# A change to a kernel

A Trainium2 kernel in raw Bass. Each change is traced through the code before it is run; then its result is given, and at the end why.

## The kernel

This version passes the check below. Parts that the changes do not touch are left out, as marked.

~~~python
from contextlib import ExitStack
import concourse.bass as bass
from concourse import mybir
from concourse.alu_op_type import AluOpType as ALU
P = 128
F32 = mybir.dt.float32
BF16 = mybir.dt.bfloat16
I32 = mybir.dt.int32
U32 = mybir.dt.uint32
ACT = mybir.ActivationFunctionType
AX_X = mybir.AxisListType.X
LN_EPS = 1e-5
def adaln_moe_kernel(nc, x, ids, w1, b1, w2, b2, gamma, beta, router_w,
                     expert_gate, expert_up, expert_down, shared_gate, shared_up, shared_down, out):
    B, S, H = x.shape
    L, _, A = w1.shape
    E, _, FF = expert_gate.shape
    K2 = FF // P
    T = B * S
    assert S == P and H == P and K2 == 2
    GROUPS = 2
    GB = B // GROUPS
    OVER = (T - P) // P
    TILES = E + OVER
    NO, RES = H, H + 1
    ROW = 2 * H + 1
    SEGMENTS = [(0, 3), (3, 6), (6, B)]
    NO_TOKEN = 4 * T
    slots = nc.dram_tensor("slots", (TILES * P, ROW), F32, kind="Internal").ap()
    out_rows = out.rearrange("b s h -> (b s) h")
    with ExitStack() as ctx:
        def sb(name, shape, dt=F32):
            return ctx.enter_context(nc.sbuf_tensor(name, shape, dt))
        def sem(name):
            return ctx.enter_context(nc.semaphore(name))
        bank = [ctx.enter_context(nc.psum_tensor(f"bank{i}", [P, 512], F32)) for i in range(8)]
        ident = sb("ident", [P, P])
        tri = sb("tri", [P, P], BF16)
        ones = sb("ones", [P, P], BF16)
        rev = sb("rev", [P, E])
        before = sb("before", [E, E], BF16)
        behind = sb("behind", [1, E], BF16)
        thresholds = sb("thresholds", [E, OVER])
        bounds = sb("bounds", [1, OVER, E - 1])
        warm = sb("warm", [P, P], BF16)
        lang_no = sb("lang_no", [P, 1])
        empty_row = sb("empty_row", [P, ROW])
        x_tok = sb("x_tok", [P, B, H])
# ... lines 49 to 52 left out
        gamma_rows = sb("gamma_rows", [L, H])
        beta_rows = sb("beta_rows", [L, H])
        rw_rows = sb("rw_rows", [E, H])
        gu_sh = sb("gu_sh", [P, 2, FF])
        down_sh = sb("down_sh", [P, K2, H])
        gu_ex = sb("gu_ex", [P, E, 2 * FF])
        down_ex = sb("down_ex", [P, E, K2, H])
        lang_hot = sb("lang_hot", [L, B])
        params = sb("params", [P, 3 * B + E])
# ... lines 62 to 77 left out
        hot = sb("hot", [P, B, E], BF16)
        over_k = sb("over_k", [E, OVER])
        over_n = sb("over_n", [E, 1], BF16)
        base = sb("base", [P, B])
# ... lines 82 to 87 left out
        slot = sb("slot", [P, B], U32)
        past = sb("past", [1, OVER, E - 1])
        over_ex_f = sb("over_ex_f", [1, OVER])
        over_ex = sb("over_ex", [1, OVER], I32)
        rows = sb("rows", [P, B, ROW])
        sg = sb("sg", [P, 2, 512])
        hs = sb("hs", [P, K2, T])
        slot_rows = sb("slot_rows", [P, TILES, ROW])
        exT = sb("exT", [P, 2, P])
        eg = sb("eg", [P, 2, FF])
        eh = sb("eh", [P, 3, FF])
        ehT = sb("ehT", [P, 2, K2, P])
        y = sb("y", [P, 4, H])
        x_in = [sem(f"x_in{i}") for i in range(2)]
        ids_in, b1_in, w1_in, w2_in, par_in = sem("ids_in"), sem("b1_in"), sem("w1_in"), sem("w2_in"), sem("par_in")
        sh_in, gu_in, down_in = sem("sh_in"), sem("gu_in"), sem("down_in")
        pool_const, dve_const = sem("pool_const"), sem("dve_const")
        lang_hot_done, params_ps, params_done = sem("lang_hot_done"), sem("params_ps"), sem("params_done")
# ... lines 106 to 111 left out
        route, hot_done, pos_ps, pos_read = sem("route"), sem("hot_done"), sem("pos_ps"), sem("pos_read")
        count_ps, over_n_done, shift_ps, warm_set = sem("count_ps"), sem("over_n_done"), sem("shift_ps"), sem("warm_set")
        slot_done, over_ex_done = sem("slot_done"), sem("over_ex_done")
        n_ps, scaled = sem("n_ps"), sem("scaled")
        fill, rows_out = sem("fill"), sem("rows_out")
        sg_ps, su_ps, sg_done, hs_done = sem("sg_ps"), sem("su_ps"), sem("sg_done"), sem("hs_done")
        sd_ps, r_done = sem("sd_ps"), sem("r_done")
        PIECES = [(0, 2), (2, 5), (5, 9), (9, TILES)]
        slot_in = [sem(f"slot_in{i}") for i in range(len(PIECES))]
        exT_ps, exT_done, gu_ps, eg_done = sem("exT_ps"), sem("exT_done"), sem("gu_ps"), sem("eg_done")
        eh_done, ehT_ps, ehT_done = sem("eh_done"), sem("ehT_ps"), sem("ehT_done")
        y_ps, y_done = sem("y_ps"), sem("y_done")
        y_out = [sem(f"y_out{i}") for i in range(4)]
        def piece_of(j):
            return next(i for i, (a, b) in enumerate(PIECES) if a <= j < b)
        EX_X, EX_GU, EX_H, EX_Y = (2, 5), (0, 1), (4, 7), (3, 6)
        SH_BANKS = [(4, 7), (0, 1)]
        def h_place(b):
            bk = bank[(2, 3, 6, 7)[2 * (b // GB) + b % 2]]
            at = (b % GB) // 2
            return bk[0:A, at * S:(at + 1) * S]
        def load_numbers(engine, row, n, high):
            values = []
            for i in range(0, n, 4):
                regs = [engine.alloc_register(f"{row.name}_{k}") for k in range(i, min(i + 4, n))]
                engine.reg_load(regs, row[0:1, i:i + len(regs)])
                values += [engine.snap(r, min_val=0, max_val=high) for r in regs]
            return values
        block = ctx.enter_context(nc.Block())
        @block.sync
        def _(sp):
            xr = x.rearrange("b s h -> s b h")
            sp.dma_start(x_tok[:, 0:GB, :], xr[:, 0:GB, :]).then_inc(x_in[0], 16)
            sp.dma_start(ids_sb[:], ids.rearrange("(a b) -> a b", a=1).to_broadcast([L, B])).then_inc(ids_in, 16)
            sp.dma_start(x_tok[:, GB:B, :], xr[:, GB:B, :]).then_inc(x_in[1], 16)
            sp.dma_start(b1_rows[:], b1).then_inc(b1_in, 16)
            sp.dma_start(w2_all[0:A, :, :], w2.rearrange("l a h -> a l h")).then_inc(w2_in, 16)
            sp.dma_start(w2_all[A:A + 1, :, :], b2.rearrange("(a l) h -> a l h", a=1)).then_inc(w2_in, 16)
            sp.dma_start(gamma_rows[:], gamma).then_inc(par_in, 16)
            sp.dma_start(beta_rows[:], beta).then_inc(par_in, 16)
            sp.dma_start(rw_rows[:], router_w).then_inc(par_in, 16)
            sp.dma_start(gu_sh[:, 0, :], shared_gate).then_inc(sh_in, 16)
            sp.dma_start(gu_sh[:, 1, :], shared_up).then_inc(sh_in, 16)
            sp.dma_start(down_sh[:], shared_down.rearrange("(k p) h -> p k h", p=P)).then_inc(sh_in, 16)
            sp.wait_ge(dve_const, 3)
            sp.dma_start(slots.rearrange("(j p) w -> p j w", p=P),
                         empty_row[:].unsqueeze(1).to_broadcast([P, TILES, ROW])).then_inc(fill, 16)
            sp.dma_start(gu_ex[:, :, 0:FF], expert_gate.rearrange("e d f -> d e f")).then_inc(gu_in, 16)
            sp.dma_start(gu_ex[:, :, FF:2 * FF], expert_up.rearrange("e d f -> d e f")).then_inc(gu_in, 16)
            sp.dma_start(down_ex[:], expert_down.rearrange("e (k p) h -> p e k h", p=P)).then_inc(down_in, 16)
            sp.wait_ge(rows_out, 16 * B)
            for i, (a, b) in enumerate(PIECES):
                sp.dma_start(slot_rows[:, a:b, :], slots[a * P:b * P, :].rearrange("(j p) w -> p j w", p=P)
                             ).then_inc(slot_in[i], 16)
        @block.gpsimd
        def _(pool):
            nc.gpsimd.memset(ident[:], 0.0).then_inc(pool_const, 1)
            pool.wait_ge(pool_const, 1)
            nc.gpsimd.affine_select(out=ident[:], in_=ident[:], compare_op=ALU.not_equal, fill=1.0, base=0,
                                    pattern=[[-1, P]], channel_multiplier=1).then_inc(pool_const, 1)
            nc.gpsimd.iota(lang_no[:], [[0, 1]], base=0, channel_multiplier=1,
                           allow_small_or_imprecise_dtypes=True).then_inc(pool_const, 1)
            pool.wait_ge(ids_in, 16)
            lang = load_numbers(nc.gpsimd, ids_sb, B, L - 1)
            pool.wait_ge(w1_in, 16)
            for b in range(0, B, 2):
                nc.gpsimd.tensor_copy(w1_sel[:, b:b + 1, :], w1_all[:, bass.ds(lang[b], 1), :]).then_inc(w1_even, 1)
            nc.gpsimd.memset(tri[:], 1.0).then_inc(pool_const, 1)
            nc.gpsimd.memset(before[:], float(P)).then_inc(pool_const, 1)
            pool.wait_ge(pool_const, 5)
            nc.gpsimd.affine_select(out=tri[:], in_=tri[:], compare_op=ALU.is_gt, fill=0.0, base=0,
                                    pattern=[[1, P]], channel_multiplier=-1).then_inc(pool_const, 1)
            nc.gpsimd.affine_select(out=before[:], in_=before[:], compare_op=ALU.is_gt, fill=0.0, base=0,
                                    pattern=[[1, E]], channel_multiplier=-1).then_inc(pool_const, 1)
            nc.gpsimd.iota(rev[:], [[-1, E]], base=E, channel_multiplier=0,
                           allow_small_or_imprecise_dtypes=True).then_inc(pool_const, 1)
            nc.gpsimd.iota(behind[:], [[-P, E]], base=P * (E - 1), channel_multiplier=0,
                           allow_small_or_imprecise_dtypes=True).then_inc(pool_const, 1)
            nc.gpsimd.iota(thresholds[:], [[P, OVER]], base=P, channel_multiplier=0,
                           allow_small_or_imprecise_dtypes=True).then_inc(pool_const, 1)
            nc.gpsimd.iota(bounds[:], [[P, OVER], [-P, E - 1]], base=P * (E - 2), channel_multiplier=0,
                           allow_small_or_imprecise_dtypes=True).then_inc(pool_const, 1)
            nc.gpsimd.iota(rows[:, :, NO].bitcast(I32), [[P, B]], base=0, channel_multiplier=1).then_inc(pool_const, 1)
            pool.wait_ge(pool_const, 12)
            pool.wait_ge(fill, 16)
            pool.wait_ge(slot_done, 1)
            for b in range(B):
                pool.wait_ge(scaled, b + 1)
                pool.wait_ge(r_done, b + 1)
                nc.gpsimd.indirect_dma_start(
                    out=slots, out_offset=bass.IndirectOffsetOnAxis(ap=slot[:, b:b + 1], axis=0),
                    in_=rows[:, b, :], in_offset=None).then_inc(rows_out, 16)
            for j in range(TILES):
                pool.wait_ge(slot_in[piece_of(j)], 16)
                pool.wait_ge(y_done, j + 1)
                nc.gpsimd.indirect_dma_start(
                    out=out_rows,
                    out_offset=bass.IndirectOffsetOnAxis(ap=slot_rows[:, j, NO:NO + 1].bitcast(U32), axis=0),
                    in_=y[:, j % 4, :], in_offset=None, bounds_check=T - 1, oob_is_err=False,
                ).then_inc(y_out[j % 4], 16)
            for i in range(4):
                pool.wait_ge(y_out[i], 16 * len(range(i, TILES, 4)))
        @block.tensor
        def _(pe):
            def keep_warm(n, blocks=4):
                for _ in range(n):
                    nc.tensor.matmul(bank[7][:, 0:blocks * P], warm[:], warm[:].unsqueeze(1).to_broadcast([P, blocks, P]),
                                     start=True, stop=True)
            pe.wait_ge(warm_set, 1)
            keep_warm(8)
            pe.wait_ge(pool_const, 2)
            for g in range(GROUPS):
                pe.wait_ge(x_in[g], 16)
# ... lines 225 to 242 left out
            for g in range(GROUPS):
# ... lines 244 to 246 left out
                for b in range(g * GB, (g + 1) * GB):
                    pe.wait_ge(hT_odd if b % 2 else hT_even, b // 2 + 1)
                    last = nc.tensor.matmul(bank[4 + g][:, (b % GB) * H:(b % GB + 1) * H], hT[:, b, :],
                                            w2_all[:, bass.ds(lang[b], 1), :], start=False, stop=(b % GB == GB - 1),
                                            skip_group_check=True)
                last.then_inc(v_ps, 1)
            pe.wait_ge(par_in, 48)
            pe.wait_ge(params_done, 1)
            nc.tensor.matmul(bank[0][:, 0:B], gamma_rows[:], lang_hot[:], start=True, stop=True)
            nc.tensor.matmul(bank[0][:, B:2 * B], beta_rows[:], lang_hot[:], start=True, stop=True)
            nc.tensor.transpose(bank[0][:, 3 * B:3 * B + E], rw_rows[:], ident[0:E, 0:E]).then_inc(params_ps, 1)
            keep_warm(8)
            pe.wait_ge(params_done, 2)
            def turn_z(b, at):
                pe.wait_ge(z_done, b + 1)
                return nc.tensor.transpose(at, z[:, b, :], ident[:])
            def router(g):
                for b in range(g * GB, (g + 1) * GB):
                    if b in (4, 5):
                        pe.wait_ge(nT_dve, b - 3)
                    else:
                        pe.wait_ge(nT_act, b + 1 if b < 4 else b - 1)
                    last = nc.tensor.matmul(bank[2][:, b * E:(b + 1) * E], nT[:, b, :], params[:, 3 * B:3 * B + E],
                                            start=True, stop=True)
                return last
            def shared_up(i, u):
                (a, b), k = SEGMENTS[i // K2], i % K2
                if i >= 2:
                    pe.wait_ge(hs_done, i - 1)
                nc.tensor.matmul(bank[SH_BANKS[k][u]][:, 0:(b - a) * S], gu_sh[:, u, k * P:(k + 1) * P],
                                 nT[:, a:b, :], start=True, stop=True).then_inc(su_ps if u else sg_ps, 1)
            def shared_down(s):
                pe.wait_ge(hs_done, K2 * (s + 1))
                pe.wait_ge(scaled, B)
                for b in range(*SEGMENTS[s]):
                    if b >= 2:
                        pe.wait_ge(r_done, b - 1)
                    for k in range(K2):
                        last = nc.tensor.matmul(bank[(3, 6)[b % 2]][:, 0:H], hs[:, k, b * S:(b + 1) * S],
                                                down_sh[:, k, :], start=(k == 0), stop=(k == K2 - 1))
                    last.then_inc(sd_ps, 1)
            for b in range(GB):
                keep_warm(1, 2)
                last = turn_z(b, bank[0][:, b * S:(b + 1) * S])
            last.then_inc(zT_ps, 1)
            for b in (4, 5):
                keep_warm(1, 2)
                last = turn_z(b, bank[1][:, (b - 4) * S:(b - 3) * S])
            last.then_inc(zT_ps, 1)
            keep_warm(2)
            pe.wait_ge(sh_in, 48)
# ... lines 298 to 305 left out
            for g in range(GROUPS):
                for b in range(g * GB, (g + 1) * GB):
                    last = nc.tensor.transpose(bank[3 + 3 * g][:, (b % GB) * H:(b % GB + 1) * H], nT[:, b, :], ident[:])
                last.then_inc(n_ps, 1)
            pe.wait_ge(pool_const, 12)
            pe.wait_ge(dve_const, 4)
            pe.wait_ge(hot_done, 1)
            for b in range(B):
                last = nc.tensor.matmul(bank[5][0:E, E:E + 1], hot[:, b, :], ones[:, 0:1], start=(b == 0), stop=(b == B - 1))
            last.then_inc(count_ps, 1)
            nc.tensor.matmul(bank[2][:, 0:B * E], tri[:], hot[:], start=True, stop=False, skip_group_check=True)
            for b in range(B - 1):
                last = nc.tensor.matmul(bank[2][:, (b + 1) * E:B * E], ones[:],
                                        hot[:, b:b + 1, :].to_broadcast([P, B - 1 - b, E]),
                                        start=False, stop=(b == B - 2), skip_group_check=True)
            last.then_inc(pos_ps, 1)
            shared_up(1, 0)
            pe.wait_ge(over_n_done, 1)
            nc.tensor.matmul(bank[5][:, 0:E], ones[0:1, :], behind[:], start=True, stop=False)
            nc.tensor.matmul(bank[5][:, 0:E], over_n[:].to_broadcast([E, P]), before[:],
                             start=False, stop=True).then_inc(shift_ps, 1)
            shared_up(1, 1)
            for s in range(len(SEGMENTS)):
                if s + 1 < len(SEGMENTS):
                    shared_up(K2 * (s + 1), 0)
                shared_down(s)
                if s + 1 < len(SEGMENTS):
                    shared_up(K2 * (s + 1), 1)
                    shared_up(K2 * (s + 1) + 1, 0)
                    shared_up(K2 * (s + 1) + 1, 1)
            def turn_x(j):
                pe.wait_ge(slot_in[piece_of(j)], 16)
                if j >= 2:
                    pe.wait_ge(exT_done, j - 1)
                nc.tensor.transpose(bank[EX_X[j % 2]][:, 0:P], slot_rows[:, j, 0:H], ident[:]).then_inc(exT_ps, 1)
            def gate_up(j):
                pe.wait_ge(exT_done, j + 1)
                if j >= 2:
                    pe.wait_ge(eh_done, j - 1)
                if j < E:
                    for i in range(2 * K2):
                        last = nc.tensor.matmul(bank[EX_GU[j % 2]][:, i * P:(i + 1) * P],
                                                gu_ex[:, j, i * P:(i + 1) * P], exT[:, j % 2, :], start=True, stop=True)
                else:
                    last = nc.tensor.matmul(bank[EX_GU[j % 2]][:], exT[:, j % 2, :], gu_ex[:, bass.ds(expert[j], 1), :],
                                            start=True, stop=True)
                last.then_inc(gu_ps, 1)
            def turn_h(j):
                o = j - E
                pe.wait_ge(eh_done, j + 1)
                if o >= 2:
                    pe.wait_ge(ehT_done, o - 1)
                for k in range(K2):
                    last = nc.tensor.transpose(bank[EX_H[j % 2]][:, k * P:(k + 1) * P], eh[:, j % 3, k * P:(k + 1) * P],
                                               ident[:])
                last.then_inc(ehT_ps, 1)
            def down(j):
                if j < E:
                    pe.wait_ge(eh_done, j + 1)
                else:
                    pe.wait_ge(ehT_done, j - E + 1)
                if j >= 2:
                    pe.wait_ge(y_done, j - 1)
                for k in range(K2):
                    hidden = eh[:, j % 3, k * P:(k + 1) * P] if j < E else ehT[:, j % 2, k, :]
                    last = nc.tensor.matmul(bank[EX_Y[j % 2]][:, 0:H], hidden, down_ex[:, bass.ds(expert[j], 1), k, :],
                                            start=(k == 0), stop=(k == K2 - 1))
                last.then_inc(y_ps, 1)
            expert = list(range(E))
            pe.wait_ge(over_ex_done, 1)
            expert += load_numbers(nc.tensor, over_ex, OVER, E - 1)
            keep_warm(26)
            turn_x(0)
            pe.wait_ge(gu_in, 32)
            pe.wait_ge(down_in, 16)
            pe.wait_ge(r_done, B)
            for j in range(TILES + 2):
                if j + 1 < TILES:
                    turn_x(j + 1)
                if j < TILES:
                    gate_up(j)
                if 2 <= j:
                    down(j - 2)
                if E <= j - 1 < TILES:
                    turn_h(j - 1)
        @block.scalar
        def _(act):
            act.dma_start(w1_all[:], w1.rearrange("l h a -> h l a")).then_inc(w1_in, 16)
            act.wait_ge(warm_set, 2)
            nc.scalar.activation(std[:, 0:1], eps[:], ACT.Sqrt)
            for g in range(GROUPS):
                act.wait_ge(xT_ps, g + 1)
                nc.scalar.activation(xT[:, g * GB:(g + 1) * GB, :], bank[g][:], ACT.Copy).then_inc(xT_done, 1)
            act.wait_ge(params_done, 1)
            for g in range(GROUPS):
                act.wait_ge(hT_ps, 2 * g + 1)
# ... lines 402 to 416 left out
            def gate_silu(i):
                n = (SEGMENTS[i // K2][1] - SEGMENTS[i // K2][0]) * S
                act.wait_ge(sg_ps, i + 1)
                if i >= 2:
                    act.wait_ge(hs_done, i - 1)
                nc.scalar.activation(sg[:, i % 2, 0:n], bank[SH_BANKS[i % K2][0]][:, 0:n], ACT.Silu).then_inc(sg_done, 1)
            def scale_rows(b):
                act.wait_ge(n_ps, b // GB + 1)
                nc.scalar.activation(rows[:, b, 0:H], bank[3 + 3 * (b // GB)][:, (b % GB) * H:(b % GB + 1) * H],
                                     ACT.Copy, scale=score[:, b:b + 1]).then_inc(scaled, 1)
            gate_silu(0)
            act.wait_ge(top_done, 1)
            nc.scalar.activation(half_tanh[:], top[:], ACT.Tanh, scale=0.5).then_inc(tanh_done, 1)
            act.wait_ge(score_done, 1)
            for b in range(GB):
                scale_rows(b)
            gate_silu(1)
            for b in range(GB, B):
                scale_rows(b)
            for i in range(2, K2 * len(SEGMENTS)):
                gate_silu(i)
            def x_evacuate(j):
                act.wait_ge(exT_ps, j + 1)
                if j >= 2:
                    act.wait_ge(gu_ps, j - 1)
                nc.scalar.activation(exT[:, j % 2, :], bank[EX_X[j % 2]][:, 0:P], ACT.Copy).then_inc(exT_done, 1)
            x_evacuate(0)
            for j in range(TILES):
                if j + 1 < TILES:
                    x_evacuate(j + 1)
                act.wait_ge(gu_ps, j + 1)
                if j >= 2:
                    act.wait_ge(eh_done, j - 1)
                nc.scalar.activation(eg[:, j % 2, :], bank[EX_GU[j % 2]][:, 0:FF], ACT.Silu).then_inc(eg_done, 1)
        @block.vector
        def _(dve):
            nc.vector.memset(warm[:], 0.0).then_inc(warm_set, 1)
# ... lines 454 to 456 left out
            dve.wait_ge(dve_const, 2)
            nc.vector.memset(empty_row[:, NO:NO + 1].bitcast(I32), NO_TOKEN).then_inc(dve_const, 1)
            nc.vector.memset(ones[:], 1.0).then_inc(dve_const, 1)
            dve.wait_ge(ids_in, 16)
            dve.wait_ge(pool_const, 3)
# ... lines 462 to 474 left out
            def statistics(g):
                dve.wait_ge(v_ps, g + 1)
                for b in range(g * GB, (g + 1) * GB):
                    nc.vector.bn_stats(stats[:, b, :], bank[4 + g][:, (b % GB) * H:(b % GB + 1) * H]
                                       ).then_inc(stats_done, 1)
                for b in range(g * GB, (g + 1) * GB):
                    dve.wait_ge(stats_done, b + 1)
                    nc.vector.bn_aggr(mv[:, b, :], stats[:, b, :]).then_inc(mv_done, 1)
            def normalize(g):
                dve.wait_ge(std_done, g + 1)
                nc.vector.reciprocal(rstd[:, g * GB:(g + 1) * GB], std[:, g * GB:(g + 1) * GB]).then_inc(rstd_done, 1)
                dve.wait_ge(rstd_done, g + 1)
                for b in range(g * GB, (g + 1) * GB):
                    nc.vector.tensor_scalar(z[:, b, :], bank[4 + g][:, (b % GB) * H:(b % GB + 1) * H],
                                            mv[:, b, 0:1], rstd[:, b:b + 1], ALU.subtract, ALU.mult).then_inc(z_done, 1)
            statistics(0)
            dve.wait_ge(params_ps, 2)
            nc.vector.tensor_copy(params[:, 0:2 * B], bank[0][:, 0:2 * B])
            nc.vector.tensor_copy(params[:, 3 * B:3 * B + E], bank[0][:, 3 * B:3 * B + E]).then_inc(params_done, 1)
            statistics(1)
            normalize(0)
            normalize(1)
            dve.wait_ge(params_done, 2)
            dve.wait_ge(zT_ps, 2)
            for b in (4, 5):
# ... lines 500 to 502 left out
            def shared_hidden(i):
                (a, b), k = SEGMENTS[i // K2], i % K2
                dve.wait_ge(sg_done, i + 1)
                dve.wait_ge(su_ps, i + 1)
                nc.vector.tensor_tensor(hs[:, k, a * S:b * S], sg[:, i % 2, 0:(b - a) * S],
                                        bank[SH_BANKS[k][1]][:, 0:(b - a) * S], ALU.mult).then_inc(hs_done, 1)
            def residual(s):
                for b in range(*SEGMENTS[s]):
                    dve.wait_ge(sd_ps, b + 1)
                    nc.vector.tensor_tensor(rows[:, b, RES:RES + H], bank[(3, 6)[b % 2]][:, 0:H], x_tok[:, b, :], ALU.add
                                            ).then_inc(r_done, 1)
            dve.wait_ge(logits_ps, 1)
            dve.wait_ge(pool_const, 12)
            logits = bank[2][:, 0:B * E].rearrange("p (b e) -> p b e", b=B)
            nc.vector.tensor_reduce(top[:], logits, AX_X, ALU.max).then_inc(top_done, 1)
# ... lines 518 to 523 left out
            dve.wait_ge(tanh_done, 1)
            nc.vector.tensor_scalar(score[:], half_tanh[:], 0.5, 0.5, ALU.mult, ALU.add).then_inc(score_done, 1)
            dve.wait_ge(route, 2)
            nc.vector.tensor_reduce(first[:], ranked[:], AX_X, ALU.max).then_inc(route, 1)
            dve.wait_ge(route, 3)
            nc.vector.tensor_tensor(hot[:], ranked[:], first[:].unsqueeze(2).to_broadcast([P, B, E]),
                                    ALU.is_equal).then_inc(hot_done, 1)
            nc.vector.tensor_scalar(base[:], first[:], -float(P), float(P * E), ALU.mult, ALU.add).then_inc(route, 1)
            shared_hidden(0)
            dve.wait_ge(count_ps, 1)
            nc.vector.tensor_scalar(over_k[:], thresholds[:], bank[5][0:E, E:E + 1], None, ALU.is_lt, ALU.add,
                                    accum_out=over_n[:]).then_inc(over_n_done, 1)
            dve.wait_ge(pos_ps, 1)
            dve.wait_ge(hot_done, 1)
            before_me = bank[2][:, 0:B * E].rearrange("p (b e) -> p b e", b=B)
            nc.vector.tensor_tensor(place_hot[:], before_me, hot[:], ALU.mult).then_inc(pos_read, 1)
            dve.wait_ge(pos_read, 1)
            nc.vector.tensor_reduce(place[:], place_hot[:], AX_X, ALU.add).then_inc(route, 1)
            dve.wait_ge(route, 5)
            nc.vector.tensor_tensor(slot_fix[:], place[:], base[:], ALU.add).then_inc(route, 1)
            dve.wait_ge(shift_ps, 1)
            nc.vector.tensor_tensor(shift_hot[:], hot[:], bank[5][:, 0:E].unsqueeze(1).to_broadcast([P, B, E]),
# ... lines 546 to 557 left out
            dve.wait_ge(route, 10)
            nc.vector.tensor_reduce(over_ex_f[:], past[:], AX_X, ALU.add).then_inc(route, 1)
            dve.wait_ge(route, 11)
            nc.vector.tensor_copy(over_ex[:], over_ex_f[:]).then_inc(over_ex_done, 1)
            for s in range(1, len(SEGMENTS)):
                for k in range(K2):
                    shared_hidden(s * K2 + k)
                residual(s)
            def gated(j):
                dve.wait_ge(eg_done, j + 1)
                if j >= 3:
                    if j - 3 < E:
                        dve.wait_ge(y_ps, j - 2)
                    else:
                        dve.wait_ge(ehT_ps, j - 3 - E + 1)
                nc.vector.tensor_tensor(eh[:, j % 3, :], eg[:, j % 2, :], bank[EX_GU[j % 2]][:, FF:2 * FF],
                                        ALU.mult).then_inc(eh_done, 1)
            def finish(j):
                dve.wait_ge(y_ps, j + 1)
                dve.wait_ge(slot_in[piece_of(j)], 16)
                if j >= 4:
                    dve.wait_ge(y_out[j % 4], 16 * (j // 4))
                nc.vector.tensor_tensor(y[:, j % 4, :], bank[EX_Y[j % 2]][:, 0:H], slot_rows[:, j, RES:RES + H],
                                        ALU.add).then_inc(y_done, 1)
            def h_evacuate(j):
                dve.wait_ge(ehT_ps, j - E + 1)
                if j - E >= 2:
                    dve.wait_ge(y_ps, j - 1)
                nc.vector.tensor_copy(ehT[:, j % 2, :, :], bank[EX_H[j % 2]][:, 0:FF]).then_inc(ehT_done, 1)
            for j in range(TILES + 2):
                if j >= 2:
                    finish(j - 2)
                if j < TILES:
                    gated(j)
                if E <= j - 1 < TILES:
                    h_evacuate(j - 1)
_INS = ["x", "itok_B_0_8", "L0_cond_W1", "L0_cond_b1", "L0_cond_W2", "L0_cond_b2", "L0_cond_gamma", "L0_cond_beta",
        "L0_ffn_router_w", "L0_ffn_expert_gate", "L0_ffn_expert_up", "L0_ffn_expert_down",
        "L0_ffn_shared_gate", "L0_ffn_shared_up", "L0_ffn_shared_down"]
def kernel(**inputs):
# ... lines 598 to 603 left out
    for name in _INS:
        a = _np.ascontiguousarray(inputs[name])
        arrays[f"in_{name}_dram"] = a
        args.append(nc.dram_tensor(f"in_{name}_dram", a.shape, _mybir.dt.from_np(a.dtype), kind="ExternalInput").ap())
    out = nc.dram_tensor("out_dram", inputs["x"].shape, _mybir.dt.float32, kind="ExternalOutput").ap()
# ... lines 609 to 612 left out
~~~

## The check

Each version is built for the chip and then run in the instruction-level simulator with its race detector on. The run must end, and the outputs must be finite and agree with the reference within bounds. A version can fail by a data race, a semaphore race, a deadlock, NaN or inf, wrong values, a read of memory that it has not written, or a refusal by the build. The simulator fills memory that was never written with NaN and refuses most reads of bytes that still belong to an earlier tile.

## Change 1, to the kernel above

~~~diff
--- before.py
+++ after.py
@@ -22,6 +22,8 @@
     GB = B // GROUPS
     OVER = (T - P) // P
     TILES = E + OVER
+    RARE = 4
+    COUNT = 2 * E
     NO, RES = H, H + 1
     ROW = 2 * H + 1
     SEGMENTS = [(0, 3), (3, 6), (6, B)]
@@ -38,8 +40,8 @@
         tri = sb("tri", [P, P], BF16)
         ones = sb("ones", [P, P], BF16)
         rev = sb("rev", [P, E])
-        before = sb("before", [E, E], BF16)
-        behind = sb("behind", [1, E], BF16)
+        before = sb("before", [E, E + 1], BF16)
+        behind = sb("behind", [1, E + 1], BF16)
         thresholds = sb("thresholds", [E, OVER])
         bounds = sb("bounds", [1, OVER, E - 1])
         warm = sb("warm", [P, P], BF16)
@@ -88,6 +90,7 @@
         slot = sb("slot", [P, B], U32)
         past = sb("past", [1, OVER, E - 1])
         over_ex_f = sb("over_ex_f", [1, OVER])
+        over_size = sb("over_size", [1, 1], I32)
         over_ex = sb("over_ex", [1, OVER], I32)
         rows = sb("rows", [P, B, ROW])
         sg = sb("sg", [P, 2, 512])
@@ -97,7 +100,7 @@
         eg = sb("eg", [P, 2, FF])
         eh = sb("eh", [P, 3, FF])
         ehT = sb("ehT", [P, 2, K2, P])
-        y = sb("y", [P, 4, H])
+        y = sb("y", [P, TILES, H])
         x_in = [sem(f"x_in{i}") for i in range(2)]
         ids_in, b1_in, w1_in, w2_in, par_in = sem("ids_in"), sem("b1_in"), sem("w1_in"), sem("w2_in"), sem("par_in")
         sh_in, gu_in, down_in = sem("sh_in"), sem("gu_in"), sem("down_in")
@@ -116,12 +119,21 @@
         fill, rows_out = sem("fill"), sem("rows_out")
         sg_ps, su_ps, sg_done, hs_done = sem("sg_ps"), sem("su_ps"), sem("sg_done"), sem("hs_done")
         sd_ps, r_done = sem("sd_ps"), sem("r_done")
-        PIECES = [(0, 2), (2, 5), (5, 9), (9, TILES)]
+        PIECES = [(E, E + 2), (E + 2, E + RARE), (0, 3), (3, E), (E + RARE, TILES)]
         slot_in = [sem(f"slot_in{i}") for i in range(len(PIECES))]
-        exT_ps, exT_done, gu_ps, eg_done = sem("exT_ps"), sem("exT_done"), sem("gu_ps"), sem("eg_done")
-        eh_done, ehT_ps, ehT_done = sem("eh_done"), sem("ehT_ps"), sem("ehT_done")
-        y_ps, y_done = sem("y_ps"), sem("y_done")
-        y_out = [sem(f"y_out{i}") for i in range(4)]
+        class Run:
+            def __init__(self, name, tiles):
+                self.tiles = tiles
+                self.n = len(tiles)
+                self.over = sum(t >= E for t in tiles)
+                for step in ("exT_ps", "exT_done", "gu_ps", "eg_done", "eh_done", "ehT_ps", "ehT_done",
+                             "y_ps", "y_done", "y_out"):
+                    self.__dict__[step] = sem(f"{name}_{step}")
+        rare = Run("rare", list(range(E + RARE, TILES)))
+        main = Run("main", list(range(E, E + RARE)) + list(range(E)))
+        def rare_in_use(engine):
+            engine.wait_ge(over_ex_done, 2)
+            return engine.value_load(over_size[0:1, 0:1], min_val=-P, max_val=P * (OVER - 1)) > P * (RARE - 1)
         def piece_of(j):
             return next(i for i, (a, b) in enumerate(PIECES) if a <= j < b)
         EX_X, EX_GU, EX_H, EX_Y = (2, 5), (0, 1), (4, 7), (3, 6)
@@ -182,10 +194,10 @@
             nc.gpsimd.affine_select(out=tri[:], in_=tri[:], compare_op=ALU.is_gt, fill=0.0, base=0,
                                     pattern=[[1, P]], channel_multiplier=-1).then_inc(pool_const, 1)
             nc.gpsimd.affine_select(out=before[:], in_=before[:], compare_op=ALU.is_gt, fill=0.0, base=0,
-                                    pattern=[[1, E]], channel_multiplier=-1).then_inc(pool_const, 1)
+                                    pattern=[[1, E + 1]], channel_multiplier=-1).then_inc(pool_const, 1)
             nc.gpsimd.iota(rev[:], [[-1, E]], base=E, channel_multiplier=0,
                            allow_small_or_imprecise_dtypes=True).then_inc(pool_const, 1)
-            nc.gpsimd.iota(behind[:], [[-P, E]], base=P * (E - 1), channel_multiplier=0,
+            nc.gpsimd.iota(behind[:], [[-P, E + 1]], base=P * (E - 1), channel_multiplier=0,
                            allow_small_or_imprecise_dtypes=True).then_inc(pool_const, 1)
             nc.gpsimd.iota(thresholds[:], [[P, OVER]], base=P, channel_multiplier=0,
                            allow_small_or_imprecise_dtypes=True).then_inc(pool_const, 1)
@@ -201,16 +213,20 @@
                 nc.gpsimd.indirect_dma_start(
                     out=slots, out_offset=bass.IndirectOffsetOnAxis(ap=slot[:, b:b + 1], axis=0),
                     in_=rows[:, b, :], in_offset=None).then_inc(rows_out, 16)
-            for j in range(TILES):
-                pool.wait_ge(slot_in[piece_of(j)], 16)
-                pool.wait_ge(y_done, j + 1)
-                nc.gpsimd.indirect_dma_start(
-                    out=out_rows,
-                    out_offset=bass.IndirectOffsetOnAxis(ap=slot_rows[:, j, NO:NO + 1].bitcast(U32), axis=0),
-                    in_=y[:, j % 4, :], in_offset=None, bounds_check=T - 1, oob_is_err=False,
-                ).then_inc(y_out[j % 4], 16)
-            for i in range(4):
-                pool.wait_ge(y_out[i], 16 * len(range(i, TILES, 4)))
+            def tiles_out(run):
+                for i, tile in enumerate(run.tiles):
+                    pool.wait_ge(slot_in[piece_of(tile)], 16)
+                    pool.wait_ge(run.y_done, i + 1)
+                    nc.gpsimd.indirect_dma_start(
+                        out=out_rows,
+                        out_offset=bass.IndirectOffsetOnAxis(ap=slot_rows[:, tile, NO:NO + 1].bitcast(U32), axis=0),
+                        in_=y[:, tile, :], in_offset=None, bounds_check=T - 1, oob_is_err=False,
+                    ).then_inc(run.y_out, 16)
+                pool.wait_ge(run.y_out, 16 * run.n)
+            with nc.gpsimd.If(rare_in_use(nc.gpsimd)):
+                tiles_out(rare)
+            tiles_out(main)
+            pool.wait_ge(slot_in[-1], 16)
         @block.tensor
         def _(pe):
             def keep_warm(n, blocks=4):
@@ -252,11 +268,10 @@
                 last.then_inc(v_ps, 1)
             pe.wait_ge(par_in, 48)
             pe.wait_ge(params_done, 1)
-            nc.tensor.matmul(bank[0][:, 0:B], gamma_rows[:], lang_hot[:], start=True, stop=True)
-            nc.tensor.matmul(bank[0][:, B:2 * B], beta_rows[:], lang_hot[:], start=True, stop=True)
-            nc.tensor.transpose(bank[0][:, 3 * B:3 * B + E], rw_rows[:], ident[0:E, 0:E]).then_inc(params_ps, 1)
+            nc.tensor.matmul(bank[1][:, 0:B], gamma_rows[:], lang_hot[:], start=True, stop=True)
+            nc.tensor.matmul(bank[1][:, B:2 * B], beta_rows[:], lang_hot[:], start=True, stop=True)
+            nc.tensor.transpose(bank[1][:, 3 * B:3 * B + E], rw_rows[:], ident[0:E, 0:E]).then_inc(params_ps, 1)
             keep_warm(8)
-            pe.wait_ge(params_done, 2)
             def turn_z(b, at):
                 pe.wait_ge(z_done, b + 1)
                 return nc.tensor.transpose(at, z[:, b, :], ident[:])
@@ -277,18 +292,20 @@
                                  nT[:, a:b, :], start=True, stop=True).then_inc(su_ps if u else sg_ps, 1)
             def shared_down(s):
                 pe.wait_ge(hs_done, K2 * (s + 1))
-                pe.wait_ge(scaled, B)
+                pe.wait_ge(scaled, GB)
+                pe.wait_ge(pos_read, 1)
                 for b in range(*SEGMENTS[s]):
                     if b >= 2:
                         pe.wait_ge(r_done, b - 1)
                     for k in range(K2):
-                        last = nc.tensor.matmul(bank[(3, 6)[b % 2]][:, 0:H], hs[:, k, b * S:(b + 1) * S],
+                        last = nc.tensor.matmul(bank[(3, 2)[b % 2]][:, 0:H], hs[:, k, b * S:(b + 1) * S],
                                                 down_sh[:, k, :], start=(k == 0), stop=(k == K2 - 1))
                     last.then_inc(sd_ps, 1)
             for b in range(GB):
                 keep_warm(1, 2)
                 last = turn_z(b, bank[0][:, b * S:(b + 1) * S])
             last.then_inc(zT_ps, 1)
+            pe.wait_ge(params_done, 2)
             for b in (4, 5):
                 keep_warm(1, 2)
                 last = turn_z(b, bank[1][:, (b - 4) * S:(b - 3) * S])
@@ -311,7 +328,7 @@
             pe.wait_ge(dve_const, 4)
             pe.wait_ge(hot_done, 1)
             for b in range(B):
-                last = nc.tensor.matmul(bank[5][0:E, E:E + 1], hot[:, b, :], ones[:, 0:1], start=(b == 0), stop=(b == B - 1))
+                last = nc.tensor.matmul(bank[5][0:E, COUNT:COUNT + 1], hot[:, b, :], ones[:, 0:1], start=(b == 0), stop=(b == B - 1))
             last.then_inc(count_ps, 1)
             nc.tensor.matmul(bank[2][:, 0:B * E], tri[:], hot[:], start=True, stop=False, skip_group_check=True)
             for b in range(B - 1):
@@ -321,73 +338,79 @@
             last.then_inc(pos_ps, 1)
             shared_up(1, 0)
             pe.wait_ge(over_n_done, 1)
-            nc.tensor.matmul(bank[5][:, 0:E], ones[0:1, :], behind[:], start=True, stop=False)
-            nc.tensor.matmul(bank[5][:, 0:E], over_n[:].to_broadcast([E, P]), before[:],
+            nc.tensor.matmul(bank[5][:, 0:E + 1], ones[0:1, :], behind[:], start=True, stop=False)
+            nc.tensor.matmul(bank[5][:, 0:E + 1], over_n[:].to_broadcast([E, P]), before[:],
                              start=False, stop=True).then_inc(shift_ps, 1)
             shared_up(1, 1)
             for s in range(len(SEGMENTS)):
                 if s + 1 < len(SEGMENTS):
                     shared_up(K2 * (s + 1), 0)
+                    shared_up(K2 * (s + 1), 1)
                 shared_down(s)
                 if s + 1 < len(SEGMENTS):
-                    shared_up(K2 * (s + 1), 1)
                     shared_up(K2 * (s + 1) + 1, 0)
                     shared_up(K2 * (s + 1) + 1, 1)
-            def turn_x(j):
-                pe.wait_ge(slot_in[piece_of(j)], 16)
-                if j >= 2:
-                    pe.wait_ge(exT_done, j - 1)
-                nc.tensor.transpose(bank[EX_X[j % 2]][:, 0:P], slot_rows[:, j, 0:H], ident[:]).then_inc(exT_ps, 1)
-            def gate_up(j):
-                pe.wait_ge(exT_done, j + 1)
-                if j >= 2:
-                    pe.wait_ge(eh_done, j - 1)
-                if j < E:
-                    for i in range(2 * K2):
-                        last = nc.tensor.matmul(bank[EX_GU[j % 2]][:, i * P:(i + 1) * P],
-                                                gu_ex[:, j, i * P:(i + 1) * P], exT[:, j % 2, :], start=True, stop=True)
-                else:
-                    last = nc.tensor.matmul(bank[EX_GU[j % 2]][:], exT[:, j % 2, :], gu_ex[:, bass.ds(expert[j], 1), :],
-                                            start=True, stop=True)
-                last.then_inc(gu_ps, 1)
-            def turn_h(j):
-                o = j - E
-                pe.wait_ge(eh_done, j + 1)
-                if o >= 2:
-                    pe.wait_ge(ehT_done, o - 1)
-                for k in range(K2):
-                    last = nc.tensor.transpose(bank[EX_H[j % 2]][:, k * P:(k + 1) * P], eh[:, j % 3, k * P:(k + 1) * P],
-                                               ident[:])
-                last.then_inc(ehT_ps, 1)
-            def down(j):
-                if j < E:
-                    pe.wait_ge(eh_done, j + 1)
-                else:
-                    pe.wait_ge(ehT_done, j - E + 1)
-                if j >= 2:
-                    pe.wait_ge(y_done, j - 1)
-                for k in range(K2):
-                    hidden = eh[:, j % 3, k * P:(k + 1) * P] if j < E else ehT[:, j % 2, k, :]
-                    last = nc.tensor.matmul(bank[EX_Y[j % 2]][:, 0:H], hidden, down_ex[:, bass.ds(expert[j], 1), k, :],
-                                            start=(k == 0), stop=(k == K2 - 1))
-                last.then_inc(y_ps, 1)
-            expert = list(range(E))
+            def expert_tiles(run, expert):
+                def turn_x(i):
+                    pe.wait_ge(slot_in[piece_of(run.tiles[i])], 16)
+                    if i >= 2:
+                        pe.wait_ge(run.exT_done, i - 1)
+                    nc.tensor.transpose(bank[EX_X[i % 2]][:, 0:P], slot_rows[:, run.tiles[i], 0:H], ident[:]
+                                        ).then_inc(run.exT_ps, 1)
+                def gate_up(i):
+                    pe.wait_ge(run.exT_done, i + 1)
+                    if i >= 2:
+                        pe.wait_ge(run.eh_done, i - 1)
+                    if i < run.over:
+                        last = nc.tensor.matmul(bank[EX_GU[i % 2]][:], exT[:, i % 2, :],
+                                                gu_ex[:, bass.ds(expert[i], 1), :], start=True, stop=True)
+                    else:
+                        for k in range(2 * K2):
+                            last = nc.tensor.matmul(bank[EX_GU[i % 2]][:, k * P:(k + 1) * P],
+                                                    gu_ex[:, expert[i], k * P:(k + 1) * P], exT[:, i % 2, :],
+                                                    start=True, stop=True)
+                    last.then_inc(run.gu_ps, 1)
+                def turn_h(i):
+                    pe.wait_ge(run.eh_done, i + 1)
+                    if i >= 2:
+                        pe.wait_ge(run.ehT_done, i - 1)
+                    for k in range(K2):
+                        last = nc.tensor.transpose(bank[EX_H[i % 2]][:, k * P:(k + 1) * P],
+                                                   eh[:, i % 3, k * P:(k + 1) * P], ident[:])
+                    last.then_inc(run.ehT_ps, 1)
+                def down(i):
+                    if i < run.over:
+                        pe.wait_ge(run.ehT_done, i + 1)
+                    else:
+                        pe.wait_ge(run.eh_done, i + 1)
+                    if i >= 2:
+                        pe.wait_ge(run.y_done, i - 1)
+                    for k in range(K2):
+                        hidden = ehT[:, i % 2, k, :] if i < run.over else eh[:, i % 3, k * P:(k + 1) * P]
+                        last = nc.tensor.matmul(bank[EX_Y[i % 2]][:, 0:H], hidden,
+                                                down_ex[:, bass.ds(expert[i], 1), k, :],
+                                                start=(k == 0), stop=(k == K2 - 1))
+                    last.then_inc(run.y_ps, 1)
+                turn_x(0)
+                for i in range(run.n + 2):
+                    if i + 1 < run.n:
+                        turn_x(i + 1)
+                    if i < run.n:
+                        gate_up(i)
+                    if i >= 2:
+                        down(i - 2)
+                    if 1 <= i <= run.over:
+                        turn_h(i - 1)
             pe.wait_ge(over_ex_done, 1)
-            expert += load_numbers(nc.tensor, over_ex, OVER, E - 1)
-            keep_warm(26)
-            turn_x(0)
+            expert = load_numbers(nc.tensor, over_ex, OVER, E - 1)
+            pe.wait_ge(r_done, B)
             pe.wait_ge(gu_in, 32)
             pe.wait_ge(down_in, 16)
-            pe.wait_ge(r_done, B)
-            for j in range(TILES + 2):
-                if j + 1 < TILES:
-                    turn_x(j + 1)
-                if j < TILES:
-                    gate_up(j)
-                if 2 <= j:
-                    down(j - 2)
-                if E <= j - 1 < TILES:
-                    turn_h(j - 1)
+            with nc.tensor.If(rare_in_use(nc.tensor)):
+                expert_tiles(rare, expert[RARE:])
+                pe.wait_ge(rare.y_done, rare.n)
+            keep_warm(26)
+            expert_tiles(main, expert[:RARE] + list(range(E)))
         @block.scalar
         def _(act):
             act.dma_start(w1_all[:], w1.rearrange("l h a -> h l a")).then_inc(w1_in, 16)
@@ -435,19 +458,24 @@
                 scale_rows(b)
             for i in range(2, K2 * len(SEGMENTS)):
                 gate_silu(i)
-            def x_evacuate(j):
-                act.wait_ge(exT_ps, j + 1)
-                if j >= 2:
-                    act.wait_ge(gu_ps, j - 1)
-                nc.scalar.activation(exT[:, j % 2, :], bank[EX_X[j % 2]][:, 0:P], ACT.Copy).then_inc(exT_done, 1)
-            x_evacuate(0)
-            for j in range(TILES):
-                if j + 1 < TILES:
-                    x_evacuate(j + 1)
-                act.wait_ge(gu_ps, j + 1)
-                if j >= 2:
-                    act.wait_ge(eh_done, j - 1)
-                nc.scalar.activation(eg[:, j % 2, :], bank[EX_GU[j % 2]][:, 0:FF], ACT.Silu).then_inc(eg_done, 1)
+            def expert_tiles(run):
+                def x_evacuate(i):
+                    act.wait_ge(run.exT_ps, i + 1)
+                    if i >= 2:
+                        act.wait_ge(run.gu_ps, i - 1)
+                    nc.scalar.activation(exT[:, i % 2, :], bank[EX_X[i % 2]][:, 0:P], ACT.Copy).then_inc(run.exT_done, 1)
+                x_evacuate(0)
+                for i in range(run.n):
+                    if i + 1 < run.n:
+                        x_evacuate(i + 1)
+                    act.wait_ge(run.gu_ps, i + 1)
+                    if i >= 2:
+                        act.wait_ge(run.eh_done, i - 1)
+                    nc.scalar.activation(eg[:, i % 2, :], bank[EX_GU[i % 2]][:, 0:FF], ACT.Silu).then_inc(run.eg_done, 1)
+            with nc.scalar.If(rare_in_use(nc.scalar)):
+                expert_tiles(rare)
+                act.wait_ge(rare.eh_done, rare.n)
+            expert_tiles(main)
         @block.vector
         def _(dve):
             nc.vector.memset(warm[:], 0.0).then_inc(warm_set, 1)
@@ -488,11 +516,11 @@
                     nc.vector.tensor_scalar(z[:, b, :], bank[4 + g][:, (b % GB) * H:(b % GB + 1) * H],
                                             mv[:, b, 0:1], rstd[:, b:b + 1], ALU.subtract, ALU.mult).then_inc(z_done, 1)
             statistics(0)
-            dve.wait_ge(params_ps, 2)
-            nc.vector.tensor_copy(params[:, 0:2 * B], bank[0][:, 0:2 * B])
-            nc.vector.tensor_copy(params[:, 3 * B:3 * B + E], bank[0][:, 3 * B:3 * B + E]).then_inc(params_done, 1)
             statistics(1)
             normalize(0)
+            dve.wait_ge(params_ps, 2)
+            nc.vector.tensor_copy(params[:, 0:2 * B], bank[1][:, 0:2 * B])
+            nc.vector.tensor_copy(params[:, 3 * B:3 * B + E], bank[1][:, 3 * B:3 * B + E]).then_inc(params_done, 1)
             normalize(1)
             dve.wait_ge(params_done, 2)
             dve.wait_ge(zT_ps, 2)
@@ -509,7 +537,7 @@
             def residual(s):
                 for b in range(*SEGMENTS[s]):
                     dve.wait_ge(sd_ps, b + 1)
-                    nc.vector.tensor_tensor(rows[:, b, RES:RES + H], bank[(3, 6)[b % 2]][:, 0:H], x_tok[:, b, :], ALU.add
+                    nc.vector.tensor_tensor(rows[:, b, RES:RES + H], bank[(3, 2)[b % 2]][:, 0:H], x_tok[:, b, :], ALU.add
                                             ).then_inc(r_done, 1)
             dve.wait_ge(logits_ps, 1)
             dve.wait_ge(pool_const, 12)
@@ -531,7 +559,7 @@
             nc.vector.tensor_scalar(base[:], first[:], -float(P), float(P * E), ALU.mult, ALU.add).then_inc(route, 1)
             shared_hidden(0)
             dve.wait_ge(count_ps, 1)
-            nc.vector.tensor_scalar(over_k[:], thresholds[:], bank[5][0:E, E:E + 1], None, ALU.is_lt, ALU.add,
+            nc.vector.tensor_scalar(over_k[:], thresholds[:], bank[5][0:E, COUNT:COUNT + 1], None, ALU.is_lt, ALU.add,
                                     accum_out=over_n[:]).then_inc(over_n_done, 1)
             dve.wait_ge(pos_ps, 1)
             dve.wait_ge(hot_done, 1)
@@ -559,38 +587,39 @@
             nc.vector.tensor_reduce(over_ex_f[:], past[:], AX_X, ALU.add).then_inc(route, 1)
             dve.wait_ge(route, 11)
             nc.vector.tensor_copy(over_ex[:], over_ex_f[:]).then_inc(over_ex_done, 1)
+            nc.vector.tensor_copy(over_size[:], bank[5][0:1, E:E + 1]).then_inc(over_ex_done, 1)
             for s in range(1, len(SEGMENTS)):
                 for k in range(K2):
                     shared_hidden(s * K2 + k)
                 residual(s)
-            def gated(j):
-                dve.wait_ge(eg_done, j + 1)
-                if j >= 3:
-                    if j - 3 < E:
-                        dve.wait_ge(y_ps, j - 2)
-                    else:
-                        dve.wait_ge(ehT_ps, j - 3 - E + 1)
-                nc.vector.tensor_tensor(eh[:, j % 3, :], eg[:, j % 2, :], bank[EX_GU[j % 2]][:, FF:2 * FF],
-                                        ALU.mult).then_inc(eh_done, 1)
-            def finish(j):
-                dve.wait_ge(y_ps, j + 1)
-                dve.wait_ge(slot_in[piece_of(j)], 16)
-                if j >= 4:
-                    dve.wait_ge(y_out[j % 4], 16 * (j // 4))
-                nc.vector.tensor_tensor(y[:, j % 4, :], bank[EX_Y[j % 2]][:, 0:H], slot_rows[:, j, RES:RES + H],
-                                        ALU.add).then_inc(y_done, 1)
-            def h_evacuate(j):
-                dve.wait_ge(ehT_ps, j - E + 1)
-                if j - E >= 2:
-                    dve.wait_ge(y_ps, j - 1)
-                nc.vector.tensor_copy(ehT[:, j % 2, :, :], bank[EX_H[j % 2]][:, 0:FF]).then_inc(ehT_done, 1)
-            for j in range(TILES + 2):
-                if j >= 2:
-                    finish(j - 2)
-                if j < TILES:
-                    gated(j)
-                if E <= j - 1 < TILES:
-                    h_evacuate(j - 1)
+            def expert_tiles(run):
+                def gated(i):
+                    dve.wait_ge(run.eg_done, i + 1)
+                    if i >= 3:
+                        dve.wait_ge(run.ehT_ps if i - 3 < run.over else run.y_ps, i - 2)
+                    nc.vector.tensor_tensor(eh[:, i % 3, :], eg[:, i % 2, :], bank[EX_GU[i % 2]][:, FF:2 * FF],
+                                            ALU.mult).then_inc(run.eh_done, 1)
+                def finish(i):
+                    tile = run.tiles[i]
+                    dve.wait_ge(run.y_ps, i + 1)
+                    dve.wait_ge(slot_in[piece_of(tile)], 16)
+                    nc.vector.tensor_tensor(y[:, tile, :], bank[EX_Y[i % 2]][:, 0:H], slot_rows[:, tile, RES:RES + H],
+                                            ALU.add).then_inc(run.y_done, 1)
+                def h_evacuate(i):
+                    dve.wait_ge(run.ehT_ps, i + 1)
+                    if i >= 2:
+                        dve.wait_ge(run.y_ps, i - 1)
+                    nc.vector.tensor_copy(ehT[:, i % 2, :, :], bank[EX_H[i % 2]][:, 0:FF]).then_inc(run.ehT_done, 1)
+                for i in range(run.n + 2):
+                    if i >= 2:
+                        finish(i - 2)
+                    if i < run.n:
+                        gated(i)
+                    if 1 <= i <= run.over:
+                        h_evacuate(i - 1)
+            with nc.vector.If(rare_in_use(nc.vector)):
+                expert_tiles(rare)
+            expert_tiles(main)
 _INS = ["x", "itok_B_0_8", "L0_cond_W1", "L0_cond_b1", "L0_cond_W2", "L0_cond_b2", "L0_cond_gamma", "L0_cond_beta",
         "L0_ffn_router_w", "L0_ffn_expert_gate", "L0_ffn_expert_up", "L0_ffn_expert_down",
         "L0_ffn_shared_gate", "L0_ffn_shared_up", "L0_ffn_shared_down"]
~~~

### Trace

1. Hunks in order.
- `RARE = 4`, `COUNT = 2 * E`.
- `before`, `behind` gain column E; new `over_size`; `y` gets one slot per tile.
- `PIECES` reordered to five; `Run` semaphores for `rare` and `main`; `rare_in_use`.
- Pool: patterns E+1 wide; `tiles_out` with one `y_out` per run, rare under `If`.
- PE: params go to bank 1, `params_done 2` wait moves later; `shared_down` uses banks 3/2 with `scaled GB` and `pos_read`; count goes to column `COUNT`; shift is E+1 wide; `shared_up` reordered; expert loop per run.
- ACT: expert loop per run.
- DVE: params copy after `normalize(0)`; residual from banks 3/2; `over_size` copy; expert loop per run.

2. Sizes. `bank[g][:]` fills `GB` blocks of 128, so GB=4, B=8, T=1024, OVER=7. E is not printed; E=8 is taken as a working value, giving TILES=15. Then rare = 12,13,14; main = 8..11 followed by 0..7, with `over`=4 and n=12. Pieces (8,10),(10,12),(0,3),(3,8),(12,15) cover every tile once. `y` grows by 5.5 KiB per partition; no space sum is needed.

3. Is `over_size` right? Column E of `behind` is 128·7 − 128·8 = −128. Column E of `before` has 8 − p > 0 for all p, so 128. Both are exact in bf16. Bank 5 column 8 holds −128 + 128·Σ`over_n`. Σ ≤ 7 gives at most 768 = `P * (OVER - 1)`. The test `> 384` means Σ ≥ 5. The shift 128(7−e) + 128·Σ before e, added to base 128e, packs overflow tiles from tile 8 upward, so tile 12 is occupied exactly when Σ ≥ 5. The branch condition matches the layout.

4. Bank 5. The count now sits in column 16, outside 0:9. DVE reads it with `.then_inc(over_n_done, 1)`, and PE waits on that before the shift matmuls. The `over_size` copy comes after `dve.wait_ge(shift_ps, 1)`, writes a 4-byte type to SBUF and raises `over_ex_done` to 2. The next writer of bank 5 is `turn_x(1)`, behind `engine.wait_ge(over_ex_done, 2)` in PE's `rare_in_use`. All four engines load `over_size` only after that wait. PE's wait for 1 is met by the `over_ex` copy, which is first in VectorE's strict FIFO (the Trainium skill, PSUM — Partial Sum Buffer).

5. Params in bank 1. Bank 1 held group 1 of x transposed, read by ACT with `xT_done` 2. The v matmuls ahead of the params matmuls wait on `hT_odd`/`hT_even` for b=4..7, which derive from that xT; the connecting lines are left out. DVE reads bank 1 after `params_ps 2`. PE overwrites it for b=4,5 only after `pe.wait_ge(params_done, 2)`. Is there a cycle? `normalize(0)` gives `z_done` 1..4 before the copy, and `params_ps` 2 needs only `par_in` and `params_done` 1, so none forms. `router` reads `params` after the moved wait.

6. What went with the moved wait? `zT_ps` 1 no longer implies `params_done` 2, because `normalize(0)` now precedes the copy. DVE has its own `dve.wait_ge(params_done, 2)`. The ACT lines that produce `nT_act`, and their waits, are left out, so this point stays open.

7. `shared_down` banks. Even b writes bank 3, last read by `scale_rows(0..3)`: `scaled` 4 covers it. Odd b writes bank 2, last read by the `place_hot` product: `pos_read` 1 covers it. Reuse at b=2 waits `r_done` 1, and at b=7 waits `r_done` 6 (residual 5, bank 2). The dropped `scaled B` guarded bank 6. Its next writer is `down(1)`, behind `turn_x`, `slot_in`, `rows_out` 128 and `pool.wait_ge(scaled, b + 1)` up to 8, so that chain orders it.

8. `shared_up` order. s=0: (2,0) and (2,1) write banks 4 and 7 after `hs_done` 1, when `shared_hidden(0)` has read bank 7 and Silu 0 has read bank 4. `shared_down(0)` needs `hs_done` 2. s=1: (4,·) needs `hs_done` 3, from DVE after `residual(0)`, whose `sd_ps` 1..3 PE has already issued. `shared_down(1)` needs 4, which DVE gives before `residual(1)`. `shared_down(2)` needs 6, from (5,·) issued at the end of s=1. `sg_ps` and `su_ps` still count in i order, so every wait is reachable.

9. Entry to the expert loop. `turn_x(0)` writes bank 2, now read by `residual`; `pe.wait_ge(r_done, B)` stands before it. Banks 0, 1, 4 and 7 were released by `hs_done` 6, which also covers `keep_warm(26)` on bank 7.

10. Main loop by hand.
- i=0: `turn_x(1)`, `gate_up(0)`.
- i=1: `turn_h(0)` after `eh_done` 1; DVE runs `gated(1)`, `h_evacuate(0)`.
- i=2: `down(0)` needs `ehT_done` 1, which is given; `finish(0)` follows.
- i=3: `gated(3)` reuses eh slot 0 after `ehT_ps` 1; `h_evacuate(2)` waits `y_ps` 1 for ehT slot 0.
- i=4: last `turn_h(3)`, bank 7, after `ehT_done` 2; `gate_up(4)` uses static expert 0.
- i=6: `gated(6)` waits `ehT_ps` 4; `down(4)` reads eh slot 1 after `eh_done` 5.
- i=7: `gated(7)` waits `y_ps` 5, which is `down(4)`.
- i=13: `down(11)`, then `finish(11)` gives `y_done` 12.

`expert[:RARE] + range(E)` lines up with the tile list. The removed `y_out` waits in `finish` guarded a reused slot, and each tile now has its own.

11. Rare to main. With n=3, PE ends on `rare.y_done` 3, so banks 3/6, eh and ehT are finished. Banks 4/7 were released by `ehT_done` in `down`. Main's ACT and DVE work hangs on `main.exT_ps`, issued after that wait. ACT also waits `rare.eh_done` 3 before reusing `eg`. All engines read the same value, so they branch alike, and a skipped branch leaves the rare semaphores unwaited.

12. Stores. Twelve DMAs share `main.y_out`, and the only wait is the full 192. The Trainium skill, DMA: Bandwidth & Descriptors, warns against partial counts on a shared semaphore; none is used here. `pool.wait_ge(slot_in[-1], 16)` drains the fifth load when rare is skipped. Empty rows carry `NO_TOKEN` and fall to `bounds_check`. On per-engine `If` and `value_load` the Trainium skill does not say.

13. Weighing. The printed lines show no certain fault. The possible ones, in the order met, are a build objection to the new branches, then an ACT read of `params` unordered with the later copy (step 6, lines left out). The riskiest printed new access is `turn_x(1)` writing bank 5 after DVE's `over_size` read, closed by `engine.wait_ge(over_ex_done, 2)`. The forecast is a pass, with moderate confidence.

Verdict before the run: it passes the check (chance of passing: 58 in 100).

### Result

The version passed the check.

## Why change 1 passed

A near version failed with a semaphore race:

~~~text
SemaphoreRace: The program ends on core 0 but no engine of the core is ordered after these semaphore increments. Wait for each on core 0 before the program ends (a plain Pool drain also waits for Pool's own DMAs):
  semaphore $159 slot_in4: SP (I-74) (incremented it to 16)
~~~

From that version to this one:

~~~diff
--- before.py
+++ after.py
@@ -227,4 +227,5 @@
                 tiles_out(rare)
             tiles_out(main)
+            pool.wait_ge(slot_in[-1], 16)
         @block.tensor
         def _(pe):
~~~

The weakest place is the fifth load. `PIECES` now ends in `(E + RARE, TILES)`, and SP issues that load on every run with `.then_inc(slot_in[i], 16)`. Those tiles belong to `rare` alone, so the per-tile waits on `slot_in4` (in `tiles_out`, `turn_x`, `finish`) all stand inside the `If(rare_in_use(...))` blocks. The `main` tiles wait on `slot_in0` to `slot_in3`. In the kernel before the change the Pool loop `for j in range(TILES)` waited on every piece unconditionally.

The near version ends with `slot_in4` raised to 16 by SP (I-74) and no engine ordered after it. The branch was likely skipped on these inputs, since a taken branch waits on it. The deciding rule comes from the message: some engine of the core must be ordered after each DMA's increment before the program ends. The Pool drain it mentions covers Pool's own DMAs, and this one is SP's. The Trainium skill, DMA: Bandwidth & Descriptors, agrees in part: a DMA has landed once its full increment has arrived, and completion is not FIFO per issuing engine.

`pool.wait_ge(slot_in[-1], 16)` after `tiles_out(main)` stands outside the branch and is met on both paths. The effect of omitting it on a chip: not run.

The trace in hindsight. Step 12 decided it by naming `pool.wait_ge(slot_in[-1], 16)` as the drain of the fifth load when rare is skipped, though step 13 ranked the bank 5 write as riskiest. Step 2 guessed E=8. Left-out lines carried step 3 (slot arithmetic), step 5 (xT to hT chain, the other `params_ps` increment), step 6 (ACT's waits) and step 8 (calls of `shared_hidden(1)`, `residual(0)`). The pass settles that the build accepts `If` and `value_load` per engine, and that the simulator found no race on `params`. The rare branch was likely skipped, so no run shows step 11's taken path.

To carry over. When a change moves the consumers of a DMA under a run-time `If` while the DMA is still issued unconditionally, list the waits on its semaphore on the skipped path. Some engine must be ordered after the full count on every path before the program ends; a wait for it placed outside the branch does that.
